# A change to a kernel

A Trainium2 kernel in raw Bass. Each change is traced through the code before it is run; then its result is given, and at the end why.

## The inputs

From the reference program:

~~~python
kernel_name = 'mk_hybrid_d1_jaxref_r8_65fd55'
~~~

The reference program's inputs, by name, type and shape:

~~~text
L0_attn_a_x: float32 [4, 1024, 128]
L0_attn_a_conv_w: float32 [128, 1, 4]
L0_attn_a_conv_b: float32 [128]
L0_attn_a_qk_w: float32 [256, 128]
L0_attn_a_v_w: float32 [256, 128]
L0_attn_a_g_w: float32 [256, 128]
L0_attn_a_g_b: float32 [256]
L0_attn_a_o_w: float32 [128, 256]
L0_attn_a_ln_g: float32 [128]
L0_attn_a_ln_b: float32 [128]
L0_attn_a_freqs: float32 [16, 16]
L0_attn_a_gamma: float32 [16, 1, 1]
L0_attn_b_Wq: float32 [128, 128]
L0_attn_b_Wk: float32 [128, 128]
L0_attn_b_Wv: float32 [128, 128]
L0_attn_b_Wo: float32 [128, 128]
L0_ffn_wqkv: float32 [2, 128, 1536]
L0_ffn_q_scale: float32 [2, 64]
L0_ffn_k_scale: float32 [2, 64]
L0_ffn_wo: float32 [2, 512, 128]
L0_ffn_ln_g: float32 [2, 128]
L0_ffn_ln_b: float32 [2, 128]
L0_ffn_w1: float32 [2, 128, 682]
L0_ffn_b1: float32 [2, 682]
L0_ffn_w2: float32 [2, 341, 128]
L0_ffn_b2: float32 [2, 128]
~~~

## The kernel

This version passes the check below. Parts that the changes do not touch are left out, as marked.

~~~python
import math
from contextlib import ExitStack
import concourse.bass as bass
from concourse import mybir
P = 128
NB, T = 4, 1024
NT = T // P
PAD = 4
EPS = 1e-5
F32 = mybir.dt.float32
BF16 = mybir.dt.bfloat16
ALU = mybir.AluOpType
ACT = mybir.ActivationFunctionType
AX_X = mybir.AxisListType.X
DEPTH = 2
NH, DH = 8, 64
INNER = NH * DH
NPAIR = NH // 2
WIN = 64
WK = P + WIN
HID_DIM = P * 4 * 2 // 3
NHC = 3
HC = -(-HID_DIM // NHC)
QUAD = 4
NQ = NH // QUAD
NSTEP = NB * NQ
LAG = 3
PR = 4
CT = 2
TABLES = CT + 1 + 10 * CT + 2
BH, BD = 16, 8
BG = 4
NG = NB * BH // BG
PARTS = 3
KS9 = PARTS * PARTS * BD
def hidden(j):
    return min(HC, HID_DIM - j * HC)
class Count:
    def __init__(self, sem, per, credit=0):
        self.sem, self.per, self.credit = sem, per, credit
    def at(self, g, k):
        return g * self.per + (self.credit + k)
def allocators(nc, ctx, prefix):
    def sb(name, shape, dt=F32):
        return ctx.enter_context(nc.sbuf_tensor(prefix + name, shape, dt))
    def ps(name, shape, dt=F32):
        return ctx.enter_context(nc.psum_tensor(prefix + name, shape, dt))
    def sem(name):
        return nc.alloc_semaphore(prefix + name)
    return sb, ps, sem
class Norm:
    N = 512
    def __init__(self, sb, sem, keep, chunks, banks, sq=None):
        self.keep, self.chunks, self.banks = keep, chunks, banks
        self.sq = sb("n_sq", [P, 2, self.N]) if sq is None else sq
        self.hc = sb("n_hc", [P, 2, self.N])
        self.rs = sb("n_rs", [P, 2, self.N])
        self.s_centred = sem("n_centred")
        self.s_squared = sem("n_squared")
        self.s_copied = sem("n_copied")
        self.s_var = sem("n_var")
        self.s_ln = sem("n_ln")
        self.s_rstd = sem("n_rstd")
        self.s_out = sem("n_out")
# ... lines 65 to 111 left out
def ffn_stage(nc, d, keep, stage):
    X, ident = keep["X"], keep["ident"]
    with nc.cleanup_on_exit(), ExitStack() as ctx:
        sb, ps, sem = allocators(nc, ctx, f"ffn{stage}_")
        Y = sb("Y", [P, 2, NB, PAD + T])
        U = sb("U", [P, NB, PAD + T])
        Wqkv = sb("Wqkv", [P, 3, INNER])
        Wo = sb("Wo", [P, NPAIR, P])
        W1 = sb("W1", [P, 2, NHC, HC])
        W2 = sb("W2", [HC, NHC, P])
        B1 = sb("B1", [HC, 2, NHC])
        B2 = sb("B2", [P, 1])
        LG = sb("LG", [P, 1])
        LB = sb("LB", [P, 1])
        QS = sb("QS", [P, 2, DH])
        rope = sb("rope", [P, 2, NT, 2, DH])
        rope0 = sb("rope0", [P, NT, 2, DH])
        masks = sb("masks", [P, NT, P], BF16)
        H1 = sb("H1", [P, NB, P])
        RAW = sb("RAW", [P, 2, 2, NH, DH])
        SQ = sb("SQ", [P, 2, NH, DH])
        SS = sb("SS", [P, 2 * NH])
        SC = sb("SC", [P, 2, 2 * NH])
        RN = sb("RN", [P, 2, 2 * NH])
        mhalf = sb("mhalf", [P, 2 * NH])
        T1 = sb("T1", [P, 2, 2, NH, DH])
        T2 = sb("T2", [P, 2, 2, NH, DH])
        QK = sb("QK", [P, 2, NPAIR, P])
        QT = sb("QT", [P, 2, NPAIR, 2, P])
        KT = sb("KT", [P, NB, NPAIR, WK])
        Vcur = sb("Vcur", [P, NB, INNER])
        Voff = sb("Voff", [P, NB, INNER])
        NM = sb("NM", [P, PR, QUAD])
        DEN = sb("DEN", [P, PR, QUAD])
        RDEN = sb("RDEN", [P, PR, QUAD])
        PB = sb("PB", [P, PR, QUAD, P])
        PT = sb("PT", [P, 2, QUAD, P])
        OT = sb("OT", [P, NPAIR, NB, P])
        H2 = sb("H2", [P, NB, P])
        HN = sb("HN", [P, NB * P])
        AG = sb("AG", [HC, 2, NHC, NB * P])
        proj_ps = [ps(f"proj{i}", [P, 512]) for i in range(2)]
        score_ps = [ps(f"score{i}", [P, 512]) for i in range(2)]
        turn_ps = [ps(f"turn{i}", [P, 512]) for i in range(2)]
        mlp_ps = [ps(f"mlp{i}", [P, 512]) for i in range(2)]
        norm = Norm(sb, sem, keep, NB * T // Norm.N, [proj_ps[0], proj_ps[1], score_ps[0], score_ps[1]],
                    sq=T1[:, 0, :, :, :].rearrange("p c h k -> p c (h k)"))
        SQ2, HC2, RS = norm.rs[:, 1, :], norm.hc[:, 0, :], norm.rs[:, 0, :]
        s_const, s_w, s_zero, s_scaled, s_added = (sem(n) for n in ("const", "w", "zero", "scaled", "added"))
        s_half = sem("half")
        count = lambda name, per, credit=0: Count(sem(name), per, credit)
        h1_low, h1_high = count("h1_low", 1), count("h1_high", 1)
        qk_proj, v_proj = count("qk_proj", 2 * NB), count("v_proj", NB, 1)
        raw = count("raw", 2 * NB)
        sumsq, clamped, rnorm = count("sumsq", NB, 1), count("clamped", NB, 1), count("rnorm", NB, 2)
        roped, rope_sum, qk = count("roped", NB, 2), count("rope_sum", NB), count("qk", NB, 2)
        qk_turned = count("qk_turned", 2 * NB, 1)
        qt, kshift, kt = count("qt", NB, 1), count("kshift", NB), count("kt", NB, NB)
        vshift, v_ready = count("vshift", NB), count("v_ready", NB, NB)
        scores, negmax, probs = count("scores", NSTEP, NSTEP), count("negmax", NSTEP), count("probs", NSTEP, 2)
        rden, normed = count("rden", NSTEP), count("normed", NSTEP)
        p_turned, pt = count("p_turned", NSTEP, PR), count("pt", NSTEP)
        o, ot = count("o", NSTEP, NSTEP), count("ot", NSTEP, 2)
        MLP_MM = 3 + 2 * NHC + 1
        mlp_mm = count("mlp_mm", MLP_MM, MLP_MM)
        u, h2 = count("u", 1), count("h2", 1)
        centred, squared = count("centred", 1), count("squared", 1)
        lnvar, rstd, hn = count("lnvar", 1), count("rstd", 1), count("hn", 2)
        gate, value = count("gate", NHC, 1), count("value", NHC)
        gelu, hid, ynext = count("gelu", 1), count("hid", 1), count("ynext", 1, NT)
        PROJ_USE = [("qt", 1), ("kt", 1), ("q", 2), ("k", 2), ("v", 2)]
        def proj_use(kind, b):
            place = next(i for i, use in enumerate(PROJ_USE) if use[0] == kind)
            return len(PROJ_USE) * (b - PROJ_USE[place][1]) + place
        def proj_bank(kind, b):
            return proj_ps[proj_use(kind, b) % 2]
        def wait_proj_bank(pe, kind, b, g):
            step, place = divmod(proj_use(kind, b) - 2, len(PROJ_USE))
            was, ahead = PROJ_USE[place]
            c = step + ahead
            if was in "qk":
                pe.wait_ge(raw.sem, raw.at(g, 2 * c + 1 + "qk".index(was)))
            elif was == "v":
                pe.wait_ge(v_ready.sem, v_ready.at(g, c + 1))
            elif was == "qt":
                pe.wait_ge(qt.sem, qt.at(g, c + 1))
            else:
                pe.wait_ge(kt.sem, kt.at(g, c + 1))
        MLP_AT = {(1, 0): 0, (1, 1): 1, (2, 0): 2, (2, 1): 3, (3, 0): 4, (3, 1): 5}
        def groups(eng, enter, attention, quad, mlp):
            def run(g, t, l, now, before, ahead):
                for b in range(NB):
                    if b == 2 and ahead:
                        attention("h1", 0, g + 1, t + 1, l)
                    for r in range(NQ):
                        if now or NQ * b + r < LAG:
                            quad(NQ * b + r, g, t, now, before)
                        name, to = (("turn", b + 1), ("proj", b + 2))[r]
                        if to < NB and now:
                            attention(name, to, g, t, l)
                        if to >= NB and ahead:
                            attention(name, to - NB, g + 1, t + 1, l)
                        if before and (b, r) in MLP_AT:
                            mlp(MLP_AT[b, r], g - 1, t - 1, l)
            with eng.Fori(0, DEPTH) as l:
                enter(l)
                g = l * NT
                attention("h1", 0, g, 0, l)
                attention("proj", 0, g, 0, l)
                attention("turn", 0, g, 0, l)
                attention("proj", 1, g, 0, l)
                run(g, 0, l, True, False, True)
                with eng.Fori(1, NT - 1) as t:
                    run(l * NT + t, t, l, True, True, True)
                run(l * NT + NT - 1, NT - 1, l, True, True, False)
                run(l * NT + NT, NT, l, False, True, False)
        def cols(t, late=0):
            return bass.ds(t * P + (PAD - late), P)
        NLOAD = 2 + 5 * NHC + 5 + 2
        block = ctx.enter_context(nc.Block())
        @block.sync
        def _(sp):
            sp.dma_start(masks[:, :, :], d["band"]).then_inc(s_const, 16)
            sp.wait_ge(s_zero, 2)
            with sp.Fori(0, DEPTH) as l:
                sp.wait_ge(ynext.sem, l * NT + NT)
                def load(dst, src):
                    sp.dma_start(dst, src).then_inc(s_w, 16)
                load(Wqkv[:, :, :], d["wqkv"][bass.ds(l, 1), :, :].rearrange("a k (c n) -> k (a c) n", c=3))
                load(Wo[:, :, :], d["wo"][bass.ds(l, 1), :, :].rearrange("a (q k) n -> k (a q) n", k=P))
                for j in range(NHC):
                    n = hidden(j)
                    for h in range(2):
                        at = h * HID_DIM + j * HC
                        load(W1[:, h, j, 0:n], d["w1"][bass.ds(l, 1), :, at:at + n].rearrange("a k n -> k (a n)"))
                        load(B1[0:n, h, j:j + 1], d["b1"][bass.ds(l, 1), at:at + n].rearrange("a n -> n a"))
                    load(W2[0:n, j, :], d["w2"][bass.ds(l, 1), j * HC:j * HC + n, :].rearrange("a k n -> k (a n)"))
                load(B2[:, :], d["b2"][bass.ds(l, 1), :].rearrange("a n -> n a"))
                load(LG[:, :], d["ln_g"][bass.ds(l, 1), :].rearrange("a n -> n a"))
                load(LB[:, :], d["ln_b"][bass.ds(l, 1), :].rearrange("a n -> n a"))
                load(QS[:, 0, :], d["q_scale"][bass.ds(l, 1), :].broadcast_to([P, DH]))
                load(QS[:, 1, :], d["k_scale"][bass.ds(l, 1), :].broadcast_to([P, DH]))
                load(rope0[:, :, :, :], d["rope"][0])
                sp.wait_ge(s_scaled, 3 * l + 1)
                load(rope0[:, :, :, :], d["rope"][1])
        @block.tensor
        def _(pe):
            norm.tensor(pe, lambda c: X[:, c * 512:(c + 1) * 512])
            pe.wait_ge(s_const, 16)
            pe.sem_inc(scores.sem, scores.credit)
            pe.sem_inc(v_proj.sem, v_proj.credit)
            pe.sem_inc(qk_turned.sem, qk_turned.credit)
            pe.sem_inc(p_turned.sem, p_turned.credit)
            pe.sem_inc(o.sem, o.credit)
            pe.sem_inc(mlp_mm.sem, mlp_mm.credit)
            def enter(l):
                pe.wait_ge(s_w, l * (16 * NLOAD) + 16 * NLOAD)
            def attention(name, n, g, t, l):
                if name == "proj":
                    b = n
                    if b == 0:
                        pe.wait_ge(h1_low.sem, h1_low.at(g, 1))
                        pe.wait_ge(h1_high.sem, h1_high.at(g, 1))
                    for c, kind in enumerate("qkv"):
                        wait_proj_bank(pe, kind, b, g)
                        done = v_proj if kind == "v" else qk_proj
                        pe.matmul(proj_bank(kind, b)[:, :], H1[:, b, :], Wqkv[:, c, :], start=True, stop=True)\
                          .then_inc(done.sem, 1)
                if name == "turn":
                    b = n
                    pe.wait_ge(qk.sem, qk.at(g, b + 1))
                    for c, kind in enumerate(("qt", "kt")):
                        wait_proj_bank(pe, kind, b, g)
                        bank = proj_bank(kind, b)
                        for p in range(NPAIR):
                            last = pe.transpose(bank[:, p * P:(p + 1) * P], QK[:, c, p, :], ident[:, :])
                        last.then_inc(qk_turned.sem, 1)
            def quad(n, g, t, now, before):
                if now:
                    s, b, r = n, n // NQ, n % NQ
                    if r == 0:
                        pe.wait_ge(qt.sem, qt.at(g, b + 1))
                        pe.wait_ge(kt.sem, kt.at(g, b + 1))
                    pe.wait_ge(probs.sem, probs.at(g, s - 1))
                    bank = score_ps[s % 2]
                    mask = masks[:, bass.ds(t, 1), :].broadcast_to([P, QUAD, P])
                    pe.matmul(bank[:, :], keep["identb"][:, :], mask, start=True, stop=True)
                    for i in range(QUAD):
                        p, e = (r * QUAD + i) // 2, i % 2
                        for w in range(2):
                            rows = slice(w * WIN, (w + 1) * WIN)
                            last = pe.matmul(bank[rows, i * P:(i + 1) * P], QT[:, b % 2, p, e, rows],
                                             KT[:, b, p, w * WIN:w * WIN + P], start=False,
                                             stop=True, skip_group_check=True)
                    last.then_inc(scores.sem, 1)
                s = n - (LAG - 1)
                if now if s >= 0 else before:
                    pe.wait_ge(normed.sem, normed.at(g, s + 1))
                    pe.wait_ge(ot.sem, ot.at(g, s - 1))
                    for i in range(QUAD):
                        last = pe.transpose(turn_ps[s % 2][:, i * P:(i + 1) * P], PB[:, s % PR, i, :], ident[:, :])
                    last.then_inc(p_turned.sem, 1)
                s = n - LAG
                if now if s >= 0 else before:
                    b, r = s % NSTEP // NQ, s % NQ
                    pe.wait_ge(pt.sem, pt.at(g, s + 1))
                    if r == 0:
                        pe.wait_ge(v_ready.sem, v_ready.at(g, s // NQ + 1))
                    for i in range(QUAD):
                        head, e = r * QUAD + i, i % 2
                        for w, V in enumerate((Voff, Vcur)):
                            at = (i // 2) * P + w * WIN
                            last = pe.matmul(turn_ps[s % 2][e * DH:(e + 1) * DH, at:at + WIN],
                                             V[:, b, head * DH:(head + 1) * DH],
                                             PT[:, s % 2, i, w * WIN:(w + 1) * WIN], start=True, stop=True)
                    last.then_inc(o.sem, 1)
            def mlp(n, g, t, l):
                bank = mlp_ps
                if n == 0:
                    pe.wait_ge(ot.sem, ot.at(g, NSTEP))
                    pe.wait_ge(gate.sem, gate.at(g - 1, NHC))
                    for p in range(NPAIR):
                        last = pe.matmul(bank[0][:, :], Wo[:, p, :], OT[:, p, :, :], start=(p == 0),
                                         stop=(p == NPAIR - 1))
                    last.then_inc(mlp_mm.sem, 1)
                if n == 1:
                    pe.wait_ge(h2.sem, h2.at(g, 1))
                    pe.wait_ge(ynext.sem, ynext.at(g - 1, 1))
                    pe.matmul(bank[1][:, :], keep["centre"][:, :], H2[:, :, :], start=True, stop=True)\
                      .then_inc(mlp_mm.sem, 1)
                if n == 2:
                    pe.wait_ge(squared.sem, squared.at(g, 1))
                    pe.wait_ge(u.sem, u.at(g, 1))
                    pe.matmul(bank[0][:, :], keep["mean"][:, :], SQ2, start=True, stop=True)\
                      .then_inc(mlp_mm.sem, 1)
                if n in (3, 4):
                    for j in ((0,) if n == 3 else range(1, NHC)):
                        if j == 0:
                            pe.wait_ge(hn.sem, hn.at(g, 2))
                            pe.wait_ge(centred.sem, centred.at(g, 1))
                            pe.wait_ge(lnvar.sem, lnvar.at(g, 1))
                        else:
                            pe.wait_ge(value.sem, value.at(g, j))
                        pe.matmul(bank[1][0:HC, :], W1[:, 0, j, :], HN[:, :], start=True, stop=True)\
                          .then_inc(mlp_mm.sem, 1)
                        if j:
                            pe.wait_ge(gate.sem, gate.at(g, j))
                        pe.matmul(bank[0][0:HC, :], W1[:, 1, j, :], HN[:, :], start=True, stop=True)\
                          .then_inc(mlp_mm.sem, 1)
                if n == 5:
                    pe.wait_ge(hid.sem, hid.at(g, 1))
                    pe.wait_ge(value.sem, value.at(g, NHC))
                    for j in range(NHC):
                        last = pe.matmul(bank[1][:, :], W2[:, j, :], AG[:, 0, j, :], start=(j == 0),
                                         stop=(j == NHC - 1))
                    last.then_inc(mlp_mm.sem, 1)
            groups(pe, enter, attention, quad, mlp)
        @block.scalar
        def _(act):
            norm.scalar(act)
            act.sem_inc(qt.sem, qt.credit)
            act.sem_inc(v_ready.sem, v_ready.credit)
            act.sem_inc(probs.sem, probs.credit)
            act.sem_inc(ot.sem, ot.credit)
            act.wait_ge(norm.s_out, norm.chunks)
            act.wait_ge(s_zero, 5)
            def enter(l):
                act.wait_ge(s_w, l * (16 * NLOAD) + 16 * NLOAD)
            def attention(name, n, g, t, l):
                if name == "h1":
                    act.wait_ge(ynext.sem, ynext.at(g - NT, 1))
                    act.wait_ge(v_proj.sem, v_proj.at(g, 0))
                    act.activation(H1[64:P, :, :], Y[64:P, bass.ds(l, 1), :, cols(t, 1)]
                                   .rearrange("p a b c -> p (a b) c"), ACT.Copy).then_inc(h1_high.sem, 1)
                if name == "proj":
                    b = n
                    act.wait_ge(sumsq.sem, sumsq.at(g, b))
                    act.wait_ge(roped.sem, roped.at(g, b - 1))
                    for c in range(2):
                        act.wait_ge(qk_proj.sem, qk_proj.at(g, 2 * b + c + 1))
                        bank = proj_bank("qk"[c], b)[:, :].rearrange("p (h e) -> p h e", e=DH)
                        act.activation(SQ[:, c, :, :], bank, ACT.Square)
                        act.activation(RAW[:, b % 2, c, :, :], bank, ACT.Copy).then_inc(raw.sem, 1)
                    act.wait_ge(v_proj.sem, v_proj.at(g, b + 1))
                    act.wait_ge(vshift.sem, vshift.at(g, b + 1))
                    bank = proj_bank("v", b)
                    act.activation(Vcur[:, b, :], bank[:, :], ACT.Copy)
                    act.activation(Voff[WIN:P, b, :], bank[0:WIN, :], ACT.Copy).then_inc(v_ready.sem, 1)
                if name == "turn":
                    b = n
                    act.wait_ge(qk_turned.sem, qk_turned.at(g, 2 * b + 1))
                    act.wait_ge(scores.sem, scores.at(g, NQ * (b - 1)))
                    bank = proj_bank("qt", b)[:, :].rearrange("p (q c) -> p q c", q=NPAIR)
                    act.activation(QT[0:DH, b % 2, :, 0, :], bank[0:DH], ACT.Copy)
                    act.activation(QT[DH:P, b % 2, :, 1, :], bank[DH:P], ACT.Copy).then_inc(qt.sem, 1)
            def quad(n, g, t, now, before):
                if now:
                    s = n
                    act.wait_ge(negmax.sem, negmax.at(g, s + 1))
                    act.wait_ge(p_turned.sem, p_turned.at(g, s - PR + 1))
                    for i in range(QUAD):
                        last = act.activation(PB[:, s % PR, i, :], score_ps[s % 2][:, i * P:(i + 1) * P],
                                              ACT.Exp, bias=NM[:, s % PR, i:i + 1],
                                              accum_out=DEN[:, s % PR, i:i + 1])
                    last.then_inc(probs.sem, 1)
                s = n - LAG
                if now if s >= 0 else before:
                    act.wait_ge(o.sem, o.at(g, s + 1))
                    if s == 0:
                        act.wait_ge(mlp_mm.sem, mlp_mm.at(g - 1, 1))
                    b, p = s % NSTEP // NQ, (s % NQ) * QUAD // 2
                    act.activation(OT[:, p:p + QUAD // 2, b, :],
                                   turn_ps[s % 2][:, 0:QUAD // 2 * P].rearrange("p (q c) -> p q c", c=P),
                                   ACT.Copy).then_inc(ot.sem, 1)
            def mlp(n, g, t, l):
                if n == 0:
                    act.wait_ge(u.sem, u.at(g, 1))
                    act.activation(H2[0:64, :, :], U[0:64, :, cols(t)], ACT.Copy)
                    act.activation(H2[64:P, :, :], U[64:P, :, cols(t, 1)], ACT.Copy).then_inc(h2.sem, 1)
                if n == 1:
                    act.wait_ge(centred.sem, centred.at(g, 1))
                    act.activation(SQ2, HC2, ACT.Square).then_inc(squared.sem, 1)
                if n == 2:
                    act.wait_ge(mlp_mm.sem, mlp_mm.at(g, 3))
                    act.activation(RS, mlp_ps[0][:, :], ACT.Ln, bias=keep["eps"][:, :]).then_inc(lnvar.sem, 1)
                    act.wait_ge(lnvar.sem, lnvar.at(g, 1))
                    act.activation(RS, RS, ACT.Exp, scale=-0.5).then_inc(rstd.sem, 1)
                if n in (3, 4):
                    for j in ((0,) if n == 3 else range(1, NHC)):
                        act.wait_ge(mlp_mm.sem, mlp_mm.at(g, 4 + 2 * j))
                        act.activation(AG[:, 0, j, :], mlp_ps[1][0:HC, :], ACT.Identity,
                                       bias=B1[:, 0, j:j + 1]).then_inc(value.sem, 1)
                if n == 4:
                    act.wait_ge(gate.sem, gate.at(g, NHC))
                    act.activation(AG[:, 1, :, :], AG[:, 1, :, :], ACT.Gelu).then_inc(gelu.sem, 1)
            groups(act, enter, attention, quad, mlp)
        @block.vector
        def _(dve):
            dve.memset(W1[:, :, :, :], 0.0).then_inc(s_zero, 1)
            dve.memset(W2[:, :, :], 0.0).then_inc(s_zero, 1)
            dve.memset(Y[:, :, :, 0:PAD], 0.0)
            dve.memset(U[:, :, 0:PAD], 0.0).then_inc(s_zero, 1)
            dve.memset(QT[:, :, :, :, :], 0.0)
            dve.memset(KT[:, :, :, :], 0.0).then_inc(s_zero, 1)
            dve.memset(B1[:, :, :], 0.0).then_inc(s_zero, 1)
            dve.memset(Vcur[:, :, :], 0.0)
            dve.memset(Voff[:, :, :], 0.0).then_inc(s_zero, 1)
            def fill(c, hc, rs):
                b, half = c // 2, c % 2
                return dve.tensor_tensor(Y[:, 0, b, PAD + half * 512:PAD + (half + 1) * 512], hc, rs, ALU.mult)
            norm.vector(dve, fill)
            dve.wait_ge(s_zero, 6)
            dve.wait_ge(norm.s_out, norm.chunks)
            for c in (sumsq, clamped, roped, qk, kt, gate, ynext):
                dve.sem_inc(c.sem, c.credit)
            def enter(l):
                dve.wait_ge(s_w, l * (16 * NLOAD) + 16 * (NLOAD - 1))
                spread = lambda a: a.unsqueeze(1).broadcast_to([P, NT] + list(a.shape[1:]))
                dve.tensor_tensor(rope[:, 0, :, :, :], rope0[:, :, :, :], spread(QS[:, :, :]), ALU.mult)\
                   .then_inc(s_scaled, 1)
                dve.wait_ge(s_w, l * (16 * NLOAD) + 16 * NLOAD)
                for h in range(2):
                    a, b = slice(32 * h, 32 * h + 32), slice(32 - 32 * h, 64 - 32 * h)
                    dve.tensor_tensor(rope[:, 1, :, :, a], rope0[:, :, :, a], spread(QS[:, :, b]), ALU.mult)\
                       .then_inc(s_scaled, 1)
                dve.wait_ge(s_scaled, 3 * l + 3)
            def attention(name, n, g, t, l):
                if name == "h1":
                    dve.wait_ge(ynext.sem, ynext.at(g - NT, 1))
                    dve.wait_ge(v_proj.sem, v_proj.at(g, 0))
                    dve.tensor_copy(H1[0:64, :, :], Y[0:64, bass.ds(l, 1), :, cols(t)]
                                    .rearrange("p a b c -> p (a b) c")).then_inc(h1_low.sem, 1)
                if name == "proj":
                    b = n
                    dve.wait_ge(v_ready.sem, v_ready.at(g - 1, b + 1))
                    dve.wait_ge(o.sem, o.at(g - 1, NQ * (b + 1)))
                    dve.tensor_copy(Voff[0:WIN, b, :], Vcur[WIN:P, b, :]).then_inc(vshift.sem, 1)
                    dve.wait_ge(kt.sem, kt.at(g - 1, b + 1))
                    dve.wait_ge(scores.sem, scores.at(g - 1, NQ * (b + 1)))
                    dve.tensor_copy(KT[:, b, :, 0:WIN], KT[:, b, :, P:WK]).then_inc(kshift.sem, 1)
                    dve.wait_ge(raw.sem, raw.at(g, 2 * b + 2))
                    dve.wait_ge(clamped.sem, clamped.at(g, b))
                    dve.reduce_sum(SS[:, :], SQ[:, :, :, :].rearrange("p c h e -> p (c h) e"), AX_X)\
                       .then_inc(sumsq.sem, 1)
                    tab = lambda k: rope[:, k, bass.ds(t, 1), :, :].rearrange("p a c e -> p (a c) e")
                    spread = lambda a: a.unsqueeze(2).broadcast_to([P, 2, NH, a.shape[-1]])
                    dve.wait_ge(qk.sem, qk.at(g, b - 1))
                    dve.tensor_tensor(T1[:, b % 2, :, :, :], RAW[:, b % 2, :, :, :], spread(tab(0)), ALU.mult)
                    dve.wait_ge(sumsq.sem, sumsq.at(g, b + 1))
                    dve.wait_ge(rnorm.sem, rnorm.at(g, b - 1))
                    dve.tensor_scalar(SC[:, b % 2, :], SS[:, :], 1e-24, None, ALU.max).then_inc(clamped.sem, 1)
                    for h in range(2):
                        a, c = slice(32 * h, 32 * h + 32), slice(32 - 32 * h, 64 - 32 * h)
                        last = dve.tensor_tensor(T2[:, b % 2, :, :, a], RAW[:, b % 2, :, :, c],
                                                 spread(tab(1)[:, :, a]), ALU.mult)
                    last.then_inc(roped.sem, 1)
                if name == "turn":
                    b = n
                    dve.wait_ge(rope_sum.sem, rope_sum.at(g, b + 1))
                    dve.wait_ge(rnorm.sem, rnorm.at(g, b + 1))
                    dve.wait_ge(qk_turned.sem, qk_turned.at(g, 2 * b))
                    dve.tensor_tensor(QK[:, :, :, :].rearrange("p c q (e k) -> p (c q e) k", k=DH),
                                      T1[:, b % 2, :, :, :].rearrange("p c h k -> p (c h) k"),
                                      RN[:, b % 2, :].unsqueeze(2).broadcast_to([P, 2 * NH, DH]), ALU.mult)\
                       .then_inc(qk.sem, 1)
                    dve.wait_ge(qk_turned.sem, qk_turned.at(g, 2 * b + 2))
                    dve.wait_ge(kshift.sem, kshift.at(g, b + 1))
                    dve.tensor_copy(KT[:, b, :, WIN:WK], proj_bank("kt", b)[:, :].rearrange("p (q c) -> p q c", q=NPAIR))\
                       .then_inc(kt.sem, 1)
            def quad(n, g, t, now, before):
                if now:
                    s = n
                    dve.wait_ge(scores.sem, scores.at(g, s + 1))
                    dve.tensor_reduce(NM[:, s % PR, :], score_ps[s % 2][:, :].rearrange("p (i k) -> p i k", i=QUAD),
                                      AX_X, ALU.max, negate=True).then_inc(negmax.sem, 1)
                s = n - 1
                if now if s >= 0 else before:
                    dve.wait_ge(probs.sem, probs.at(g, s + 1))
                    dve.reciprocal(RDEN[:, s % PR, :], DEN[:, s % PR, :]).then_inc(rden.sem, 1)
                s = n - (LAG - 1)
                if now if s >= 0 else before:
                    dve.wait_ge(p_turned.sem, p_turned.at(g, s + 1))
                    dve.tensor_copy(PT[:, s % 2, :, :].rearrange("p i k -> p (i k)"), turn_ps[s % 2][:, :])\
                       .then_inc(pt.sem, 1)
            def mlp(n, g, t, l):
                if n == 0:
                    dve.wait_ge(mlp_mm.sem, mlp_mm.at(g, 1))
                    dve.tensor_tensor(U[:, :, cols(t)], mlp_ps[0][:, :].rearrange("p (b c) -> p b c", b=NB),
                                      Y[:, bass.ds(l, 1), :, cols(t)].rearrange("p a b c -> p (a b) c"), ALU.add)\
                       .then_inc(u.sem, 1)
                if n == 1:
                    dve.wait_ge(mlp_mm.sem, mlp_mm.at(g, 2))
                    dve.tensor_copy(HC2, mlp_ps[1][:, :]).then_inc(centred.sem, 1)
                if n == 2:
                    dve.wait_ge(centred.sem, centred.at(g, 1))
                    dve.wait_ge(rstd.sem, rstd.at(g, 1))
                    dve.tensor_tensor(HN[:, :], HC2, RS, ALU.mult).then_inc(hn.sem, 1)
                    dve.wait_ge(hn.sem, hn.at(g, 1))
                    dve.tensor_scalar(HN[:, :], HN[:, :], LG[:, :], LB[:, :], ALU.mult, ALU.add)\
                       .then_inc(hn.sem, 1)
                if n in (3, 4):
                    for j in ((0,) if n == 3 else range(1, NHC)):
                        dve.wait_ge(mlp_mm.sem, mlp_mm.at(g, 5 + 2 * j))
                        dve.tensor_scalar(AG[:, 1, j, :], mlp_ps[0][0:HC, :], B1[:, 1, j:j + 1], None, ALU.add)\
                           .then_inc(gate.sem, 1)
                if n == 4:
                    dve.wait_ge(gelu.sem, gelu.at(g, 1))
                    dve.wait_ge(value.sem, value.at(g, NHC))
                    dve.tensor_tensor(AG[:, 0, :, :], AG[:, 0, :, :], AG[:, 1, :, :], ALU.mult).then_inc(hid.sem, 1)
                if n == 5:
                    other = l * -1 + 1
                    dve.wait_ge(mlp_mm.sem, mlp_mm.at(g, MLP_MM))
                    dve.scalar_tensor_tensor(
                        out=Y[:, bass.ds(other, 1), :, cols(t)].rearrange("p a b c -> p (a b) c"),
                        in0=mlp_ps[1][:, :].rearrange("p (b c) -> p b c", b=NB), scalar=B2[:, 0:1],
                        in1=U[:, :, cols(t)], op0=ALU.add, op1=ALU.add).then_inc(ynext.sem, 1)
            groups(dve, enter, attention, quad, mlp)
            dve.wait_ge(ynext.sem, ynext.at(DEPTH * NT - 1, 1))
            for b in range(NB):
# ... lines 571 to 574 left out
        def _(pool):
            pool.memset(mhalf[:, :], -0.5).then_inc(s_half, 1)
            pool.wait_ge(s_half, 1)
            pool.sem_inc(rnorm.sem, rnorm.credit)
            def attention(name, n, g, t, l):
                if name == "proj":
                    b = n
                    pool.wait_ge(clamped.sem, clamped.at(g, b + 1))
                    pool.tensor_tensor(RN[:, b % 2, :], SC[:, b % 2, :], mhalf[:, :], ALU.pow).then_inc(rnorm.sem, 1)
                    pool.wait_ge(roped.sem, roped.at(g, b + 1))
                    pool.tensor_tensor(T1[:, b % 2, :, :, :], T1[:, b % 2, :, :, :], T2[:, b % 2, :, :, :], ALU.add)\
                        .then_inc(rope_sum.sem, 1)
            def quad(n, g, t, now, before):
                s = n - 1
                if now if s >= 0 else before:
                    pool.wait_ge(rden.sem, rden.at(g, s + 1))
                    pool.tensor_tensor(PB[:, s % PR, :, :], PB[:, s % PR, :, :],
                                       RDEN[:, s % PR, :].unsqueeze(2).broadcast_to([P, QUAD, P]), ALU.mult)\
                        .then_inc(normed.sem, 1)
            groups(pool, lambda l: None, attention, quad, lambda *a: None)
def attn_a_stage(nc, d, keep):
    X, ident = keep["X"], keep["ident"]
    with nc.cleanup_on_exit(), ExitStack() as ctx:
        sb, ps, sem = allocators(nc, ctx, "attn_a_")
        XIN = sb("XIN", [P, NB * NT, P])
        XN = sb("XN", [P, NB, PAD + T])
# ... lines 601 to 615 left out
        XC = sb("XC", [P, T])
        SQ = sb("SQ", [P, T])
        RAW = sb("RAW", [P, T])
        RN = sb("RN", [P, T])
        Q = sb("Q", [P, PAD + T])
        A = sb("A", [P, T])
        G = sb("G", [P, T])
        M = sb("M", [P, T])
        OUT = sb("OUT", [P, CT, T])
        bank = [ps(f"bank{i}", [P, 512]) for i in range(8)]
# ... lines 626 to 629 left out
        count = lambda name, per, credit=0: Count(sem(name), per, credit)
# ... lines 631 to 639 left out
        NWA = 14
        block = ctx.enter_context(nc.Block())
        @block.sync
        def _(sp):
            for b in range(NB):
                sp.dma_start(XIN[:, b * NT:(b + 1) * NT, :], d["x"][b].rearrange("(t p) c -> p t c", p=P)).then_inc(s_x, 16)
            for n in ("ident", "centre", "mean", "eps", "identb"):
                sp.dma_start(keep[n][:, :], d[n]).then_inc(s_x, 16)
# ... lines 648 to 687 left out
            def product(banks, weights, source):
                for h in range(2):
                    last = pe.matmul(banks[h][:, :], weights, source[:, h * 512:(h + 1) * 512], start=True, stop=True)
                return last
# ... lines 692 to 719 left out
        def both(banks):
            return banks
# ... lines 722 to 733 left out
            def halves(dst, banks, func, **more):
                for h in range(2):
                    last = act.activation(dst[:, h * 512:(h + 1) * 512], banks[h][:, :], func, **more)
                return last
# ... lines 738 to 767 left out
        def _(dve):
# ... lines 769 to 771 left out
            def fill(c, hc, rs):
                b, half = c // 2, c % 2
                return dve.tensor_tensor(XN[:, b, PAD + half * 512:PAD + (half + 1) * 512], hc, rs, ALU.mult)
# ... lines 775 to 779 left out
            BIG = 1.5 * 2.0 ** 23
# ... lines 781 to 783 left out
                def done(ins):
                    nonlocal k
                    k += 1
                    ins.then_inc(s_trig, 1)
                    dve.wait_ge(s_trig, k)
# ... lines 789 to 880 left out
def wait(eng, sem, value):
    if not isinstance(value, int) or value > 0:
        eng.wait_ge(sem, value)
def attn_b_stage(nc, d, keep):
    X = keep["X"]
    with nc.cleanup_on_exit(), ExitStack() as ctx:
        sb, ps, sem = allocators(nc, ctx, "attn_b_")
        XN = sb("XN", [P, NB, T])
        XB = sb("XB", [P, T])
        W = sb("W", [P, 4, P])
# ... lines 891 to 894 left out
        R = sb("R", [P, T])
        RP = sb("RP", [P, 2, PARTS, T], BF16)
        VB = sb("VB", [P, NG, NT, BG, BD + 1])
        VQ = sb("VQ", [P, BG, NT, BD + 1])
        QS = sb("QS", [KS9 + PARTS, BG, T], BF16)
        KS = sb("KS", [KS9 + PARTS, BG, T], BF16)
        ones = sb("ones", [PARTS, BG, T], BF16)
        NX = sb("NX", [P, 2, 2, NT])
        NM = sb("NM", [P, 2, NT])
        NP = sb("NP", [P, 2, PARTS, NT], BF16)
        NR = sb("NR", [P, 2, NT])
        zeros = sb("zeros", [P, NT])
        MT = sb("MT", [PARTS * NT, 2, P], BF16)
        PT = sb("PT", [P, 4, T])
        OS = sb("OS", [BD + 1, 2, T])
        OA = sb("OA", [P, 2, T])
        DA = sb("DA", [P, 2, T])
# ... lines 912 to 914 left out
        qk_dram = nc.dram_tensor("attn_b_qk_parts", (2, PARTS, NB * P, T), BF16, kind="Internal").ap()
        o_dram = nc.dram_tensor("attn_b_o", (NB * BH, BD + 1, T), F32, kind="Internal").ap()
        norm = Norm(sb, sem, keep, NB * T // 512, [o_ps[0], o_ps[1], s1_ps[0], s1_ps[1]])
        s_w, s_set, s_zeros = sem("w"), sem("set"), sem("zeros")
        count = lambda name, per: Count(sem(name), per)
# ... lines 920 to 924 left out
        UNITS = 13
        TURN = 3
# ... lines 927 to 936 left out
        CHUNKS = [(i, c) for i in reversed(range(NT)) for c in range(i // 4 + 1)]
        SLOTS = [1, 1, 1, 1, 1, 1, 2, 2, 2, 1]
        assert len(CHUNKS) == UNITS - 1 and sum(SLOTS) == UNITS
        def over_groups(eng, step, last=NG):
            for h in range(BG):
                step(0, h, True, h >= 1, h >= 2)
            with eng.Fori(1, last) as n:
                for h in range(BG):
                    step(n, h, True, True, True)
        def over_sequences(eng, work):
            work(0)
            with eng.Fori(1, NB) as b:
                work(b)
        def chunk_keys(i, c):
            return c * 512, min((c + 1) * 512, (i + 1) * P)
        block = ctx.enter_context(nc.Block())
        @block.sync
        def _(sp):
# ... lines 955 to 962 left out
            def store_parts(b):
                for w in range(2):
                    sp.wait_ge(p3.sem, p3.at(b, w + 1))
                    sp.dma_start(qk_dram[w][:, bass.ds(b * P, P), :].rearrange("a c t -> c a t"), RP[:, w, :, :])\
                      .then_inc(s_parts_out[w], 16)
# ... lines 968 to 970 left out
            def load(n, h):
                rows = bass.ds(n * (BG * BD) + h * BD, BD)
                for a in range(PARTS):
                    at = slice(a * PARTS * BD, (a + 1) * PARTS * BD)
                    q = qk_dram[0][a, rows, :].unsqueeze(0).broadcast_to([PARTS, BD, T])
                    k = qk_dram[1][:, rows, :]
                    sp.dma_start(QS[at, h, :], q).then_inc(s_load[h], 16)
                    sp.dma_start(KS[at, h, :], k).then_inc(s_load[h], 16)
            for h in range(BG):
                load(0, h)
            def step(n, h, s1, turn, s2, ahead=True):
                k = (h - 1) % BG
                if turn:
                    sp.wait_ge(s1_read.sem, s1_read.at(n, UNITS * h + TURN + 1))
                    sp.dma_start(QS[KS9:KS9 + PARTS, k, :], MT[:, k % 2, :]).then_inc(s_rows[k], 16)
                if s2:
                    k = (h - 2) % BG
                    if ahead:
                        sp.wait_ge(s2_mm.sem, s2_mm.at(n, NT * (h - 1)))
                        load(n + (h - 2 - k) // BG + 1, k)
# ... lines 991 to 994 left out
            for h in range(BG):
                step(NG - 1, h, True, True, True, ahead=h < 2)
            step(NG, 0, False, True, True, ahead=False)
            step(NG, 1, False, False, True, ahead=False)
            for i in range(2):
                sp.wait_ge(s_stored[i], 16 * NG * BG // 2)
# ... lines 1001 to 1008 left out
        def _(pe):
# ... lines 1010 to 1028 left out
            def max_unit(n, h, u):
                i, c = CHUNKS[u if u < TURN else u - 1]
                lo, hi = chunk_keys(i, c)
                bank = s1_ps[(UNITS * h + u) % 2]
                wait(pe, s1_read.sem, s1_read.at(n, UNITS * h + u - 1))
                diagonal = hi == (i + 1) * P
                if diagonal:
                    pe.matmul(bank[:, hi - lo - P:hi - lo], keep["identb"][:, :], causal[:, 0, :], start=True,
                              stop=True)
                pe.matmul(bank[:, 0:hi - lo], QS[0:KS9, h, i * P:(i + 1) * P], KS[0:KS9, h, lo:hi],
                          start=not diagonal, stop=True, skip_group_check=True).then_inc(s1_mm.sem, 1)
            def turn_unit(n, h):
                bank = s1_ps[(UNITS * h + TURN) % 2]
                k = (h - 1) % BG
                wait(pe, s1_read.sem, s1_read.at(n, UNITS * h + TURN - 1))
                pe.wait_ge(parts.sem, parts.at(n, 4 * h))
                pe.matmul(bank[0:PARTS * NT, 0:P], NP[:, k % 2, :, :].rearrange("p a i -> p (a i)"),
                          keep["identb"][:, :], start=True, stop=True).then_inc(s1_mm.sem, 1)
# ... lines 1047 to 1059 left out
            def value_unit(n, h, j):
                k = (h - 2) % BG
                if j == 0:
                    wait(pe, o_read.sem, o_read.at(n, 2 * (h - 2)))
                    pe.wait_ge(vq.sem, vq.at(n, h - 1))
                pe.wait_ge(probs.sem, probs.at(n, NT * (h - 2) + j + 1))
                for half in range(j // 4, 2):
                    lo, hi = max(j * P, half * 512), (half + 1) * 512
                    last = pe.matmul(o_ps[half][0:BD + 1, lo - half * 512:512], VQ[:, k, j, :],
                                     PT[:, j % 4, lo - j * P:hi - j * P], start=(j == 0), stop=(j % 4 == 3),
                                     skip_group_check=True)
                last.then_inc(pv.sem, 1)
            def step(n, h, s1, turn, s2):
                if s1:
                    pe.wait_ge(s_load[h], 96 * (n + 1))
# ... lines 1075 to 1078 left out
                for slot, units in enumerate(SLOTS):
                    if s2 and slot < NT:
                        exp_unit(n, h, slot)
                    for u in range(u, u + units):
                        if u == TURN:
                            if turn:
                                turn_unit(n, h)
                            elif s1:
# ... lines 1087 to 1090 left out
                    u += 1
                    if s2 and slot >= 2:
                        value_unit(n, h, slot - 2)
            over_groups(pe, step)
# ... lines 1095 to 1105 left out
        def _(act):
            norm.scalar(act)
            def split(b):
                for w in range(2):
                    act.wait_ge(rsum.sem, rsum.at(b, w + 1))
                    wait(act, s_parts_out[w], 16 * b)
                    act.activation(RP[:, w, 0, :], R[:, :], ACT.Copy).then_inc(p1.sem, 1)
                    act.wait_ge(r1.sem, r1.at(b, w + 1))
                    act.activation(RP[:, w, 1, :], R[:, :], ACT.Copy).then_inc(p2.sem, 1)
            over_sequences(act, split)
            def step(n, h, s1, turn, s2):
                if not s2:
                    return
                def copy_out(half):
                    act.wait_ge(pv.sem, pv.at(n, NT * (h - 2) + 4 * half + 4))
                    if half == 0:
                        wait(act, s_stored[h % 2], 32 * n + 16 * (h // 2 - 1))
                    act.activation(OS[:, h % 2, half * 512:(half + 1) * 512], o_ps[half][0:BD + 1, :], ACT.Copy)\
                       .then_inc(o_read.sem, 1)
# ... lines 1125 to 1136 left out
        def _(dve):
# ... lines 1138 to 1173 left out
            dve.wait_ge(v_copied.sem, NB)
            def step(n, h, s1, turn, s2):
                if s1:
                    wait(dve, pv.sem, pv.at(n, NT * (h - 3)))
# ... lines 1178 to 1183 left out
                for u in range(UNITS):
                    bank = s1_ps[(UNITS * h + u) % 2]
                    if u == TURN:
                        if turn:
                            k = (h - 1) % BG
                            dve.wait_ge(s1_mm.sem, s1_mm.at(n, UNITS * h + u + 1))
# ... lines 1190 to 1195 left out
                    elif s1:
                        i, c = CHUNKS[u if u < TURN else u - 1]
                        lo, hi = chunk_keys(i, c)
                        dve.wait_ge(s1_mm.sem, s1_mm.at(n, UNITS * h + u + 1))
# ... lines 1200 to 1220 left out
        def _(pool):
            pool.memset(zeros[:, :], 0.0).then_inc(s_zeros, 1)
            pool.wait_ge(norm.s_out, norm.chunks)
            def fetch(b):
                wait(pool, v_mm.sem, v_mm.at(b, 0))
                pool.tensor_copy(XB[:, :], XN[:, bass.ds(b, 1), :].rearrange("p a t -> p (a t)")).then_inc(xb.sem, 1)
            over_sequences(pool, fetch)
            pool.wait_ge(s_zeros, 1)
            def step(n, h, s1, turn, s2):
                i = h % 2
                pool.wait_ge(maxima.sem, maxima.at(n, h + 1))
# ... lines 1232 to 1243 left out
def output_stage(nc, out, keep):
    X, ident = keep["X"], keep["ident"]
    with nc.cleanup_on_exit(), ExitStack() as ctx:
        sb, ps, sem = allocators(nc, ctx, "out_")
        O = sb("O", [P, NB * NT, P])
        bank = [ps(f"bank{i}", [P, 512]) for i in range(4)]
        s_turned, s_copied, s_stored = sem("turned"), sem("copied"), sem("stored")
        N = NB * NT // 4
        block = ctx.enter_context(nc.Block())
        @block.tensor
        def _(pe):
            for n in range(N):
                if n >= 4:
                    pe.wait_ge(s_copied, n - 3)
                for i in range(4):
                    at = (4 * n + i) * P
                    last = pe.transpose(bank[n % 4][:, i * P:(i + 1) * P], X[:, at:at + P], ident[:, :])
                last.then_inc(s_turned, 1)
        @block.vector
        def _(dve):
            for n in range(N):
                dve.wait_ge(s_turned, n + 1)
                dve.tensor_copy(O[:, 4 * n:4 * n + 4, :].rearrange("p t c -> p (t c)"), bank[n % 4][:, :])\
                   .then_inc(s_copied, 1)
        @block.sync
        def _(sp):
            for n in range(N):
                sp.wait_ge(s_copied, n + 1)
                b, t = n // 2, n % 2 * 4
                sp.dma_start(out[b, t * P:(t + 4) * P, :].rearrange("(t p) c -> p t c", p=P),
                             O[:, 4 * n:4 * n + 4, :]).then_inc(s_stored, 16)
            sp.wait_ge(s_stored, 16 * N)
def network(nc, d, out):
    part = lambda name: {k[len(name) + 1:]: v for k, v in d.items() if k.startswith(name + "_")}
    shared = part("shared")
    with ExitStack() as ctx:
        sb = lambda name, shape, dt=F32: ctx.enter_context(nc.sbuf_tensor(name, shape, dt))
        keep = {"X": sb("X", [P, NB * T]), "ident": sb("ident", [P, P]), "identb": sb("identb", [P, P], BF16),
                "mean": sb("mean", [P, P]), "centre": sb("centre", [P, P]), "eps": sb("eps", [P, 1])}
        attn_a_stage(nc, {**shared, **part("attn_a")}, keep)
        ffn_stage(nc, {**shared, **part("ffn")}, keep, 0)
        attn_b_stage(nc, {**shared, **part("attn_b")}, keep)
        ffn_stage(nc, {**shared, **part("ffn")}, keep, 1)
        output_stage(nc, out, keep)
def causal_masks(np):
    low = np.tril(np.ones((P, P), bool))
    return np.where(np.stack([low, low.T], 1), 0.0, -3e38)
def band_masks(np):
    q = np.arange(P)[:, None]
    k = np.arange(P)[None, :] - WIN + q // WIN * WIN
    m = np.repeat(np.where((k <= q) & (q <= k + WIN), 0.0, -3e38)[:, None, :], NT, 1)
    m[:, 0, :] = np.where(k >= 0, m[:, 0, :], -3e38)
    return m
def xpos_tables(np):
    half = np.arange(0, DH, 2, dtype=np.float32)
    inv_freq = np.float32(1.0) / np.float32(10000.0) ** (half / np.float32(DH))
    t = np.arange(T, dtype=np.float32)
    freqs = (t[:, None] * inv_freq[None, :]).astype(np.float64)
    base = ((half + np.float32(0.4 * DH)) / np.float32(1.4 * DH)).astype(np.float64)
    scale = base[None, :] ** ((t - T // 2) / (WIN // 2)).astype(np.float64)[:, None]
    out = np.zeros((2, T, 2, DH))
    for i, s in enumerate((8.0 * scale, 1.0 / scale)):
        out[0, :, i] = np.concatenate([np.cos(freqs) * s] * 2, 1)
        out[1, :, i] = np.concatenate([-np.sin(freqs) * s, np.sin(freqs) * s], 1)
    return out.reshape(2, NT, P, 2, DH).transpose(0, 2, 1, 3, 4).astype(np.float32)
def rope_tables(np):
    dim = np.arange(0, BD, 2, dtype=np.float32)
    inv_freq = np.float32(1.0) / np.float32(10000.0) ** (dim / np.float32(BD))
    angle = (np.arange(T, dtype=np.float32)[None, :] * inv_freq[:, None]).astype(np.float64)
    angle = np.tile(np.repeat(angle, 2, 0), (BH, 1))
    sign = np.where(np.arange(P) % 2, 1.0, -1.0)[:, None]
    cos, sin = np.cos(angle), np.sin(angle) * sign
    s = 1.0 / np.sqrt(np.float64(BD))
    return np.stack([cos * s, sin * s, cos, sin], 1).astype(np.float32)
def kernel(**inputs):
# ... lines 1319 to 1363 left out
    for name, value in arrays.items():
        feeds[f"in_{name}_dram"] = np.ascontiguousarray(value)
        d[name] = nc.dram_tensor(f"in_{name}_dram", value.shape, mybir.dt.from_np(value.dtype),
                                 kind="ExternalInput").ap()
    out = nc.dram_tensor("out_0_dram", (NB, T, P), F32, kind="ExternalOutput").ap()
    network(nc, d, out)
    return run_bass_kernel_spmd(nc, [feeds], core_ids=[0]).results[0]["out_0_dram"]
~~~

## The check

Each version is built for the chip and then run in the instruction-level simulator with its race detector on. The run must end, and the outputs must be finite and agree with the reference within bounds. A version can fail by a data race, a semaphore race, a deadlock, NaN or inf, wrong values, a read of memory that it has not written, or a refusal by the build. The simulator fills memory that was never written with NaN and refuses most reads of bytes that still belong to an earlier tile.

## Change 1, to the kernel above

~~~diff
--- before.py
+++ after.py
@@ -179,7 +179,7 @@
         lnvar, rstd, hn = count("lnvar", 1), count("rstd", 1), count("hn", 2)
         gate, value = count("gate", NHC, 1), count("value", NHC)
         gelu, hid, ynext = count("gelu", 1), count("hid", 1), count("ynext", 1, NT)
-        PROJ_USE = [("qt", 1), ("kt", 1), ("q", 2), ("k", 2), ("v", 2)]
+        PROJ_USE = [("q", 2), ("k", 2), ("v", 2), ("qt", 1), ("kt", 1)]
         def proj_use(kind, b):
             place = next(i for i, use in enumerate(PROJ_USE) if use[0] == kind)
             return len(PROJ_USE) * (b - PROJ_USE[place][1]) + place
@@ -201,25 +201,25 @@
         def groups(eng, enter, attention, quad, mlp):
             def run(g, t, l, now, before, ahead):
                 for b in range(NB):
-                    if b == 2 and ahead:
-                        attention("h1", 0, g + 1, t + 1, l)
                     for r in range(NQ):
                         if now or NQ * b + r < LAG:
                             quad(NQ * b + r, g, t, now, before)
-                        name, to = (("turn", b + 1), ("proj", b + 2))[r]
-                        if to < NB and now:
-                            attention(name, to, g, t, l)
-                        if to >= NB and ahead:
-                            attention(name, to - NB, g + 1, t + 1, l)
+                        for name, to in (("proj", b + 2), ("turn", b + 1)) if r == 0 else ():
+                            if to < NB and now:
+                                attention(name, to, g, t, l)
+                            if to >= NB and ahead:
+                                attention(name, to - NB, g + 1, t + 1, l)
                         if before and (b, r) in MLP_AT:
                             mlp(MLP_AT[b, r], g - 1, t - 1, l)
+                    if b == 1 and ahead:
+                        attention("h1", 0, g + 1, t + 1, l)
             with eng.Fori(0, DEPTH) as l:
                 enter(l)
                 g = l * NT
                 attention("h1", 0, g, 0, l)
                 attention("proj", 0, g, 0, l)
+                attention("proj", 1, g, 0, l)
                 attention("turn", 0, g, 0, l)
-                attention("proj", 1, g, 0, l)
                 run(g, 0, l, True, False, True)
                 with eng.Fori(1, NT - 1) as t:
                     run(l * NT + t, t, l, True, True, True)
~~~

### Trace

1. The diff, in order.
 - `PROJ_USE` is reordered to q, k, v (ahead 2), then qt, kt (ahead 1). It drives `proj_use`, `proj_bank` (`proj_ps[0/1]`) and the semaphore waits in `wait_proj_bank` (raw, v_ready, qt, kt).
 - In `run`, `h1` moves from the head of b == 2 to the end of b == 1. This touches H1, h1_low, h1_high, v_proj and ynext.
 - In `run`, `proj b+2` and `turn b+1` are both called at r == 0, proj first. Before, turn was at r == 0 and proj at r == 1.
 - In the prologue, `proj 1` comes before `turn 0`.

2. Does the use numbering match the issue order? `proj_use` gives proj 0 = -10, -9, -8; proj 1 = 5*(1-2)+0.. = -5, -4, -3; turn 0 = 5*(0-1)+3.. = -2, -1. Trip b = 0 gives proj 2 = 0, 1, 2 and turn 1 = 3, 4. Trip b = 3 with `ahead` gives the next tile's proj 1 and turn 0, whose local b of 5 and 4 give 15 to 19. One tile advances 20 uses, an even number, so bank parity repeats from tile to tile. Numbers -7 and -6 are skipped at the start, but that is a pair, so the alternation holds. The order is consistent on all engines, since all use `groups`.

3. What each new bank wait asks, from `divmod(proj_use(kind, b) - 2, 5)`:
 - q of b: step b-3, place 3, a qt with c = b-2, so `qt.at(g, b-1)`.
 - k of b: the kt with c = b-2, so `kt.at(g, b-1)`.
 - v of b: place 0 of step b-2, a q with c = b, so `raw.at(g, 2b+1)`.
 - qt of b: place 1 of step b-1, a k with c = b+1, so `raw.at(g, 2b+4)`.
 - kt of b: place 2, a v with c = b+1, so `v_ready.at(g, b+2)`.
 Each names the reader of the same bank two uses earlier, so these waits cover bank reuse.

4. First trips, g = 0. proj 0 q waits qt ≥ 1+(-1) = 0, k waits kt ≥ 4-1 = 3 with credit 4, and v waits raw ≥ 1, raised by ScalarE after reading q. proj 1 q waits qt ≥ 1 (credit 1) and k waits kt ≥ 4 (credit 4). turn 0 qt waits raw ≥ 4, reached by proj 1 on ScalarE, already queued; kt waits v_ready ≥ 4+2 = 6, reached by the second v. The prologue runs.

5. Can VectorE run proj 2 before turn 1? Its `qk.at(g, b - 1)` for b = 2 is 2+1 = 3, reached by turn 0, which the prologue issued. T1, T2, RAW, SC and RN are indexed b % 2. The earlier user of slot 0 is b = 0, and turn 0 waited for `rope_sum` and `rnorm` before raising qk. SQ is held by `sumsq.at(g, b)` and RAW by `roped.at(g, b-1)`. GpSimd writes RN[b % 2] only after clamped b+1, which VectorE raises behind that qk wait. These buffers survive the swap.

6. Is proj at r == 0 too early for the old values of Voff? For the next tile's proj 0, called at b = 2 after quad 4, VectorE waits `o.at(g, 2)`. That needs o of s = 1, which TensorE issues in quad(4) as s = n - LAG = 1, just before proj. For proj 1 at b = 3, `o.at(g, 4)` needs s = 3, issued in quad(6). For proj 2 in the next tile, `o.at(g-1, 6)` needs s = 5, issued in quad(0) there as s = -3. All are ahead of the wait.

7. The moved `h1` waits `v_proj.at(g+1, 0)` = 4g+5, met by the v matmul of proj 3, which TensorE gets at b = 1, r = 0. VectorE and ScalarE reach h1 after their own proj 3, and TensorE needs H1 only at b = 2. H1 is not overwritten under a reader. For l = 0 the ynext value is at most 8, the credit.

8. Middle trip with `ahead` true, turn 3 at b = 2: TensorE has just run the next tile's proj 0. qt waits `raw.at(g, 10)` = 8g+10. Proj 0 of tile g+1 gives raw 8g+9 and 8g+10. kt waits `v_ready.at(g, 5)` = 4g+9, raised by that tile's first v. Both are met because proj 4 is issued before turn 3.

9. Last tile of a layer: `run(l * NT + NT - 1, NT - 1, l, True, True, False)`. At b = 2, r = 0 the loop takes proj with to = 4: `to < NB` fails and `ahead` is False, so nothing is called. Then turn with to = 3 is called. TensorE executes `wait_proj_bank(pe, "qt", 3, g)`: use = 5*2+3 = 13, minus 2 = 11, divmod gives (2, 1), place 1 is ("k", 2), c = 4. The wait is raw ≥ 8g + 2*4+1+1 = 8g+10. With l = 0, g = 7 that is 66.

10. Who could raise raw to 66? The only increments are in ScalarE's proj, `.then_inc(raw.sem, 1)` twice per b, with credit 0. Eight tiles of four b give 64. The next two come from proj 0 of g = 8, in the prologue of l = 1, after this run and the drain run. ScalarE, in the same b = 2 trip, enters turn 3 and waits `qk_turned.at(7, 7)` = 28*2+1+7 = 64. That needs TensorE's qt transposes of turn 3, which sit behind the raw wait. ScalarE therefore never reaches proj 0 of g = 8, and the cycle is closed.

11. Was that wait also unreachable before? With the old list, qt of b = 3 is use 10, minus 2 = 8, (1, 3), a k with c = 3: raw ≥ 8g+8 = 64, which is reached. So the demand for 66 comes from the new list combined with the absent proj 4 at the layer's end. The kt wait behind it, v_ready ≥ 4*7+4+5 = 37 against 4+32 = 36, has the same flaw.

12. Weighing. Bank reuse, double buffers, H1 and the moved call all stay ordered by waits, so no race precedes this. The stop is certain on every schedule: in `ffn_stage` 0, l = 0, tile 7, TensorE waits for raw 66 while only 64 can come, and ScalarE waits on TensorE. The forecast is a deadlock.

Verdict before the run: it deadlocks (chance of passing: 2 in 100).

### Result

The version failed with a data race.

~~~text
PsumBankConflict: PSUM bank conflict (core 0): Activation READ(ffn0_proj1) and the earlier PE WRITE(ffn0_proj1) both use PSUM bank 1, partitions 0-31, and nothing orders them: the earlier instruction is PE instruction #164 and engine Activation is only synchronized with PE instructions through #162.
Prior Instruction I-952 :  PE Matmult wait:S[ffn0_qt]>=R[PE_tmp_949] out=[dt.float32@ffn0_proj1_set:[[512, 128], [1, 512]]] in=[dt.float32@ffn0_Wqkv_set:[[1536, 128], [1, 512]], dt.float32@ffn0_H1_set+128:[[512, 128], [1, 128]]] start_tensor_calc=True stop_tensor_calc=True tile_size=(128, 128) tile_position=(0, 0)  update:S[ffn0_qk_proj]++1
Current Instruction I-2243 : ACT Activation wait:S[ffn0_qk_proj]>=R[Activation_tmp_2240] out=[dt.float32@ffn0_SQ_set+512:[[1024, 128], [1, 512]]] in=[dt.float32@ffn0_proj1_set:[[512, 128], [1, 512]], 0, 1, 0] func=ActivationFunctionType.Square 
~~~

## Trying a fix

The message pairs ScalarE's read of `ffn0_proj1` into `SQ` at offset 512 (c = 1, k of proj 0) with TensorE's #164, which reads `H1` at offset 128 (b = 1) and waits on `qt`: q of proj 1. ScalarE has counted only #162, the k matmul. The swapped prologue calls leave uses -7 and -6 empty, so uses -9 and -5 are neighbours on bank 1. Yet q waits `qt.at(0, 0)`, which is 1 and met by the credit; k of proj 1 likewise overwrites v of proj 0. Proj 1 needs `v_ready.at(g, 1)`, raised after both reads and already implied in a layer's later tiles. Steps 9 to 11 hold too: turn 3 of a layer's last tile waits for an absent proj. There quad 4 has already awaited the banks' real readers, `qt` and `kt` of b = 2.

~~~diff
--- before.py
+++ after.py
@@ -273,4 +273,6 @@
                         pe.wait_ge(h1_low.sem, h1_low.at(g, 1))
                         pe.wait_ge(h1_high.sem, h1_high.at(g, 1))
+                    if b == 1:
+                        pe.wait_ge(v_ready.sem, v_ready.at(g, 1))
                     for c, kind in enumerate("qkv"):
                         wait_proj_bank(pe, kind, b, g)
@@ -281,6 +283,8 @@
                     b = n
                     pe.wait_ge(qk.sem, qk.at(g, b + 1))
+                    final = isinstance(t, int) and t == NT - 1 and b == NB - 1
                     for c, kind in enumerate(("qt", "kt")):
-                        wait_proj_bank(pe, kind, b, g)
+                        if not final:
+                            wait_proj_bank(pe, kind, b, g)
                         bank = proj_bank(kind, b)
                         for p in range(NPAIR):
~~~

The added wait puts ScalarE's reads of k and v of proj 0 before any write of proj 1, and ScalarE reaches them without proj 1. The last turn 3 loses only unreachable waits; its banks were freed before quad 4. At the next layer `h1_low` and `h1_high` follow the last bank reads. The remaining risk is the loop variable `t`, taken not to be a Python int, or a hazard of the earlier proj; the traced buffers look covered. Chance of passing: 86 in 100.

The patched version passed the check.

The pass shows that the two hunks together are free of the race and finish both layers; the patched version was not run on a chip. The fault is cured. In the prologue q of proj 1 now also awaits the copy of v, which only k needs, so that overlap is given up. The `final` hunk had no run of its own: the deadlock that it removes is shown by the code alone.

## Why change 1 failed

The rule, from the Trainium skill's PSUM page: two engines on one bank and quadrant must be ordered. A wait met by a credit orders at most what comes before the `sem_inc` that gave it, and here every read of q, k and v comes later. In the prologue of layer 1 the same two waits are met by layer 0's turns, which come before these reads too. Before the change turn 0 ran between the two projections, and its qt and kt waited for `raw.at(g, 2)` and `v_ready.at(g, 1)`. The fault is real on a chip too: if the two accesses meet, the run ends with error 1004 and the read is mostly wrong, and an early overwrite loses k of proj 0.

The trace in hindsight. Step 3 went wrong: "Each names the reader of the same bank two uses earlier, so these waits cover bank reuse." It assumed that the use two earlier always exists. Step 2 had found "Numbers -7 and -6 are skipped at the start" but tested only parity. Step 4 then took `qt ≥ 1 (credit 1)` and `kt ≥ 4 (credit 4)` as progress and did not ask what they order. Writing the prologue's occupants per bank, q0, v0, then k1 in bank 0 and k0, then q1 in bank 1, would have shown that no wait covers k0 before q1, or v0 before k1.

Step 12's "no race precedes this" is therefore false. The arithmetic of steps 9 to 11 recounts correctly: raw 66 against 64, v_ready 37 against 36. That deadlock follows from the code, but lies at tile 7, after the race, and no run reached it. The patched version skips those two waits.

To carry over. When a bank rotation is renumbered and its waits are derived from the use two earlier, list the real occupants of each bank through every prologue and tail: a skipped use can turn a wait into one already met at the start, by a credit or by an older round, or one never met at the end.
